# Two graph-attention layers with feed-forward and top-two expert routing

A Trainium2 kernel in Tile, and a series of changes to it. Each change is traced through the code, then its result is given.

Each of 64 batches runs as a generator, `batch_layers`: projection, attention, feed-forward, a second attention layer, router logits. The main loop advances every active generator once per `step`, lowest rank first; a positive yield moves it to the next step and a negative one back into the same step's heap, and this fixes the order of the emitted code. Routed batches send rows by indirect DMA into the regions of `xs_d`, and `expert_pair` jobs load 256 rows, transpose them (`turned`), run `hidden` and `result`, and `scatter` adds the rows to `out`. The last two batches run every expert as `dense_expert` jobs. Tiles of one tag share a fixed number of slots, and dependency groups and manual dependencies order the DMAs on `xs_d` and `out`.

## The inputs

The reference program's inputs, by name, type and shape:

~~~text
x: float32 [64, 256, 256]
adj: int32 [256, 256]
L0_gnn_W: float32 [256, 256]
L0_gnn_a: float32 [128]
L0_ffn_weight: float32 [256, 256]
L0_ffn_bias: float32 [256]
L1_gnn_W: float32 [256, 256]
L1_gnn_a: float32 [512, 1]
L1_ffn_router_w: float32 [8, 256]
L1_ffn_w1: float32 [8, 256, 256]
L1_ffn_b1: float32 [8, 256]
L1_ffn_w2: float32 [8, 256, 256]
L1_ffn_b2: float32 [8, 256]
~~~

## The kernel

This version passes the check below.

~~~python
import heapq
from contextlib import ExitStack
import concourse.bass as bass
import concourse.tile as tile
from concourse import mybir
from concourse._compat import with_exitstack
from concourse.masks import make_identity
F32 = mybir.dt.float32
I32 = mybir.dt.int32
AF = mybir.ActivationFunctionType
ALU = mybir.AluOpType
AX = mybir.AxisListType
P = 128
SLOT_ENGINES = [mybir.EngineType.SP, mybir.EngineType.PE, mybir.EngineType.DVE]
SYNC = mybir.DependencyQuery.ANY_SYNC
AFTER = mybir.DependencyInfo(mybir.DependencyClass.Sync, mybir.DependencyReason.DATA)
def rows_to_all(ap: bass.AP, n: int) -> bass.AP:
    return bass.AP(tensor=ap.tensor, offset=ap.offset, ap=[[0, P], [1, n]])
@with_exitstack
def kernel_body(
    ctx: ExitStack,
    tc: tile.TileContext,
    x: bass.AP,
    adj: bass.AP,
    w0: bass.AP,
    a0: bass.AP,
    wf: bass.AP,
    bf: bass.AP,
    w1g: bass.AP,
    a1g: bass.AP,
    router: bass.AP,
    w1: bass.AP,
    b1: bass.AP,
    w2: bass.AP,
    b2: bass.AP,
    out: bass.AP,
):
    nc = tc.nc
    B, N, D = x.shape
    E = router.shape[0]
    H = 4
    HD = D // H
    KT = D // P
    NT = N // P
    EPS = 1e-5
    SLOPE0, SLOPE1 = 0.2, 0.01
    CHUNKS = (4,) * 12 + (2,) * 6 + (1, 1)
    ROUTED = sum(CHUNKS)
    DENSE = B - ROUTED
    assert DENSE > 0
    NTC = max(CHUNKS) * NT
    PAIR = 2 * P
    CAP = ROUTED * NT * P // PAIR + 1
    ROW = D + 4
    TICKS = 3
    const = ctx.enter_context(tc.tile_pool(name="const", bufs=1))
    io = ctx.enter_context(tc.tile_pool(name="io", bufs=2))
    work = ctx.enter_context(tc.tile_pool(name="work", bufs=2))
    small = ctx.enter_context(tc.tile_pool(name="small", bufs=4))
    keep = ctx.enter_context(tc.tile_pool(name="keep", bufs=1))
    psum = ctx.enter_context(tc.tile_pool(name="psum", bufs=2, space=bass.MemoryType.PSUM))
    def bank(name, shape):
        t = psum.tile([P, 2 * D], F32, tag="bank", name=name, bufs=8)
        n = 1
        for s in shape:
            n *= s
        t = t[:, :n]
        if len(shape) == 2:
            t = t.rearrange("p (a b) -> p a b", a=shape[0])
        elif len(shape) == 3:
            t = t.rearrange("p (a b c) -> p a b c", a=shape[0], b=shape[1])
        return t
    x_rows = x.rearrange("b n d -> (b n) d")
    out_rows = out.rearrange("b n d -> (b n) d")
    def load_batch(b):
        t = io.tile([P, NT, D], F32, tag="xin", name=f"xin_{b}", bufs=6)
        nc.sync.dma_start(
            out=t, in_=x_rows[b * N : (b + 1) * N, :].rearrange("(t p) d -> p t d", p=P)
        )
        return t
    def load_blocks(b):
        t = io.tile([P, N // S, KT * S], F32, tag="xblk", name=f"xblk_{b}", bufs=3)
        for g in range(P // S):
            nc.sync.dma_start(
                out=t[g * S : (g + 1) * S],
                in_=x[b].rearrange("(c q) (g f) -> g q c f", q=S, g=P // S)[g],
            )
        return t
    S = 32
    def turned(dst, blocks):
        nc.vector.transpose(
            dst.rearrange("p k (c q) -> p k c q", q=S),
            blocks.rearrange("p c (a k) -> p k c a", k=KT),
        )
        return dst
    def by_block(ap):
        return ap.rearrange("p (a k) -> p k a", k=KT)
    AHEAD, BLOCKS_AHEAD = 3, 2
    ident = const.tile([P, P], F32, tag="ident", name="ident")
    make_identity(nc, ident)
    ones = const.tile([P, P], F32, tag="ones", name="ones")
    nc.vector.memset(ones, 1.0)
    mean_w = const.tile([P, P], F32, tag="mean_w", name="mean_w")
    nc.vector.memset(mean_w, 1.0 / D)
    mhalf = const.tile([P, 2 * NT], F32, tag="mhalf", name="mhalf")
    nc.vector.memset(mhalf, -0.5)
    adj_i = work.tile([P, NT, N], adj.dtype, tag="z", name="adj_i", bufs=6)
    nc.scalar.dma_start(out=adj_i, in_=adj.rearrange("(t p) j -> p t j", p=P))
    masks = [
        const.tile([P, NT, N], F32, tag=f"mask{layer}", name=f"mask{layer}") for layer in range(2)
    ]
    def fill_mask(layer, op):
        mf = work.tile([P, NT, N], F32, tag="xT", name=f"maskf{layer}", bufs=4)
        nc.vector.tensor_scalar(mf, adj_i, 0.0, None, op0=op)
        pm = bank("pm", [NT, N])
        for t in range(NT):
            for j in range(NT):
                nc.tensor.transpose(
                    pm[:, j, t * P : (t + 1) * P], mf[:, t, j * P : (j + 1) * P], ident
                )
        nc.vector.tensor_copy(masks[layer], pm)
    fill_mask(0, ALU.is_gt)
    def center(w, cols):
        pc = bank("pc", [cols])
        for k in range(KT):
            nc.tensor.matmul(pc, mean_w, w[:, k, :], start=(k == 0), stop=(k == KT - 1))
        for k in range(KT):
            nc.vector.tensor_sub(w[:, k, :], w[:, k, :], pc)
    def gnn_weights(w, a, heads, slope, name):
        rows = lambda w, k: (
            w.rearrange("(p k) o -> k p o", k=KT) if heads > 1
            else w.rearrange("(k p) o -> k p o", k=KT)
        )[k]
        d = D // heads
        wx = const.tile([P, KT, heads, d + 3], F32, tag=name, name=name)
        for k in range(KT):
            nc.sync.dma_start(
                out=wx[:, k, :, :d],
                in_=rows(w, k).rearrange("p (h d) -> p h d", h=heads),
            )
        av = work.tile([P, 2, d], F32, tag="e", name=name + "_a", bufs=1)
        nc.scalar.dma_start(out=av.rearrange("p s d -> p (s d)"), in_=rows_to_all(a, 2 * d))
        flat = wx.rearrange("p k h c -> p k (h c)")
        return flat, lambda: score_columns(wx, av, heads, slope, name)
    def score_columns(wx, av, heads, slope, name):
        d = D // heads
        flat = wx.rearrange("p k h c -> p k (h c)")
        prod = work.tile([P, heads, d], F32, tag="hp", name=name + "_p", bufs=1)
        for k in range(KT):
            for s, c in ((0, d + 1), (1, d)):
                nc.vector.tensor_mul(
                    prod, wx[:, k, :, :d], av[:, s : s + 1, :].to_broadcast([P, heads, d])
                )
                nc.vector.tensor_reduce(wx[:, k, :, c : c + 1], prod, AX.X, ALU.add)
            nc.vector.tensor_scalar(
                wx[:, k, :, d + 1 : d + 2], wx[:, k, :, d + 1 : d + 2], 1.0 - slope, None,
                op0=ALU.mult,
            )
            nc.vector.tensor_scalar(
                wx[:, k, :, d + 2 : d + 3], wx[:, k, :, d : d + 1], slope - 1.0, None,
                op0=ALU.mult,
            )
        center(flat, heads * (d + 3))
    wx0, prepare0 = gnn_weights(w0, a0, H, SLOPE0, "wx0")
    xblk = {0: load_blocks(0)}
    xin = {0: load_batch(0)}
    prepare0()
    wx1, prepare1 = gnn_weights(w1g, a1g, 1, SLOPE1, "wx1")
    wf_in = work.tile([P, KT, D], F32, tag="xT", name="wf_in", bufs=4)
    xblk.update({b: load_blocks(b) for b in range(1, BLOCKS_AHEAD)})
    xin.update({b: load_batch(b) for b in range(1, AHEAD)})
    nc.scalar.dma_start(out=wf_in, in_=wf.rearrange("(t p) i -> p t i", p=P))
    wfT = const.tile([P, KT, D], F32, tag="wfT", name="wfT")
    bias_f = const.tile([P, D], F32, tag="bias_f", name="bias_f")
    nc.scalar.dma_start(out=bias_f, in_=rows_to_all(bf, D))
    def prepare_f():
        pw = bank("pw", [KT, D])
        for t in range(KT):
            for k in range(KT):
                nc.tensor.transpose(
                    pw[:, k, t * P : (t + 1) * P], wf_in[:, t, k * P : (k + 1) * P], ident
                )
        nc.vector.tensor_copy(wfT, pw)
        center(wfT, D)
        nc.vector.tensor_scalar(bias_f, bias_f, -1.0, None, op0=ALU.add)
    r_in = work.tile([E, D], F32, tag="x1b", name="r_in", bufs=1)
    nc.scalar.dma_start(out=r_in, in_=router)
    rT = const.tile([P, KT, E], F32, tag="rT", name="rT")
    def prepare_r():
        pr = bank("pr", [KT, E])
        for k in range(KT):
            nc.tensor.transpose(pr[:, k, :], by_block(r_in)[:, k], ident[:E, :E])
        nc.vector.tensor_copy(rT, pr)
    C_B1, WROW = KT * D, KT * D + 64
    WBUFS, XBUFS, YBUFS = 7, 5, 9
    wpack = tc.dram_tile([E, P, WROW], F32, name="wpack")
    w2s = const.tile([P, E, KT * D], F32, tag="w2s", name="w2s")
    b2s = const.tile([P, E, D], F32, tag="b2s", name="b2s")
    def pack_expert(e):
        wt = io.tile([P, WROW], F32, tag="we", name=f"wt_{e}", bufs=WBUFS)
        nc.vector.memset(wt[:, C_B1:], 0.0)
        nc.sync.dma_start(
            out=wt[:, :C_B1].rearrange("p (k f) -> p k f", k=KT),
            in_=w1[e].rearrange("(p k) f -> p k f", p=P),
        )
        nc.sync.dma_start(
            out=wt[:, C_B1 : C_B1 + KT], in_=b1[e].rearrange("(t p) -> p t", p=P)
        )
        nc.sync.dma_start(
            out=w2s[:, e, :].rearrange("p (k f) -> p k f", k=KT),
            in_=w2[e].rearrange("(k p) f -> p k f", p=P),
        )
        nc.sync.dma_start(out=b2s[:, e, :], in_=rows_to_all(b2[e], D))
        yield 90
        nc.sync.dma_start(out=wpack[e], in_=wt)
    xs_d = tc.dram_tile([(E * CAP + 1) * PAIR, ROW], F32, name="xs")
    fill = const.tile([P, 2, ROW], F32, tag="fill", name="fill")
    nc.gpsimd.memset(fill, 0.0)
    nc.gpsimd.iota(
        fill[:, :, D : D + 1].bitcast(I32), pattern=[[1, 2], [1, 1]], base=(B - 1) * N,
        channel_multiplier=2,
    )
    nc.vector.memset(fill[:, :, D + 1 : D + 2], -1.0)
    based = []
    def fill_spare():
        nc.sync.dma_start(
            out=xs_d[E * CAP * PAIR :, :].rearrange("(p t) c -> p t c", t=2), in_=fill
        )
        d = nc.sync.dma_start(
            out=out_rows[(B - 1) * N :, :].rearrange("(p t) c -> p t c", t=2), in_=fill[:, :, :D]
        )
        tc.add_to_no_dep_group("out", d.ins)
        based.append(d.ins)
        yield 90
    def once(work):
        work()
        return
        yield
    setup = [
        lambda work=work: once(work)
        for work in (prepare_f, prepare1, lambda: fill_mask(1, ALU.not_equal), prepare_r)
    ]
    setup += [lambda e=e: pack_expert(e) for e in range(E)] + [fill_spare]
    tri = const.tile([P, P], F32, tag="tri", name="tri")
    nc.gpsimd.memset(tri, 0.0)
    nc.gpsimd.affine_select(
        out=tri, in_=tri, pattern=[[1, P]], base=0, channel_multiplier=-1,
        compare_op=ALU.is_gt, fill=-1.0,
    )
    def iota(shape, pattern, base, by_partition, name):
        t = const.tile([P] + shape, F32, tag=name, name=name)
        nc.gpsimd.iota(
            t, pattern=pattern, base=base, channel_multiplier=by_partition,
            allow_small_or_imprecise_dtypes=True,
        )
        return t
    JOBS = 2 * E
    em8 = iota([E], [[1, E]], -E, 0, "em8")
    jrow = iota([JOBS], [[1, JOBS]], 0, 0, "jrow")
    region = iota([E], [[CAP, E]], 0, 0, "region")
    scan_mask = const.tile([P, E, NTC], F32, tag="scan_mask", name="scan_mask")
    nc.vector.memset(scan_mask, 1.0)
    nc.vector.memset(scan_mask[:, :, 0:1], 0.0)
    half_done = []
    def norm_stats(src):
        stats = small.tile([P, NT, 6], F32, tag="stats", name="stats")
        if half_done:
            mv, rstd = half_done[0]
            at = NT
        else:
            mv = small.tile([P, 2 * NT, 2], F32, tag="mv", name="mv", bufs=4)
            rstd = small.tile([P, 2 * NT], F32, tag="rstd", name="rstd", bufs=5)
            half_done.append((mv, rstd))
            at = 0
        for t in range(NT):
            nc.vector.bn_stats(stats[:, t, :], src[:, t, :])
            nc.vector.bn_aggr(mv[:, at + t, :], stats[:, t, :])
        if at:
            finish_norms(2 * NT)
        return mv[:, at : at + NT, :], rstd[:, at : at + NT]
    def finish_norms(n):
        mv, rstd = half_done.pop()
        nc.gpsimd.tensor_scalar_add(rstd[:, :n], mv[:, :n, 1], EPS)
        nc.gpsimd.tensor_tensor(rstd[:, :n], rstd[:, :n], mhalf[:, :n], ALU.pow)
    def transposed(src, tag="xT", bufs=4, blocks=False):
        pt = bank("pt", [KT, N])
        for t in range(NT):
            for k in range(KT):
                nc.tensor.transpose(
                    pt[:, k, t * P : (t + 1) * P],
                    by_block(src[:, t, :])[:, k] if blocks else src[:, t, k * P : (k + 1) * P],
                    ident,
                )
        dst = work.tile([P, KT, N], F32, tag=tag, name="xT", bufs=bufs)
        nc.scalar.copy(dst, pt)
        return dst
    def projected(xT, wx, heads, rstd):
        d = D // heads
        pqs = []
        for t in range(NT):
            pq = bank("pq", [heads, d + 3])
            for k in range(KT):
                nc.tensor.matmul(
                    pq.rearrange("p h c -> p (h c)"), xT[:, k, t * P : (t + 1) * P], wx[:, k, :],
                    start=(k == 0), stop=(k == KT - 1),
                )
            pqs.append(pq)
        q = work.tile([P, NT, heads, d + 3], F32, tag=f"q{heads}", name="q",
                       bufs=3 if heads > 1 else 2)
        for t, pq in enumerate(pqs):
            nc.scalar.activation(
                q[:, t, :, d:], pq[:, :, d:], AF.Exp, scale=rstd[:, t : t + 1]
            )
        return q, pqs
    def scaled(q, pqs, heads, rstd):
        d = D // heads
        for t, pq in enumerate(pqs):
            nc.vector.scalar_tensor_tensor(
                q[:, t, :, :d], pq[:, :, :d], rstd[:, t : t + 1],
                q[:, t, :, d : d + 1].to_broadcast([P, heads, d]), op0=ALU.mult, op1=ALU.mult,
            )
    q1s = []
    for i in range(2):
        t = keep.tile([P, NT, D + 1], F32, tag=f"q1_{i}", name=f"q1_{i}")
        nc.gpsimd.memset(t[:, :, D:], 1.0)
        q1s.append(t)
    def projected1(xT, rstd, b):
        q = q1s[b % 2]
        pqs = []
        for t in range(NT):
            pq = bank("pq", [D + 3])
            for k in range(KT):
                nc.tensor.matmul(
                    pq, xT[:, k, t * P : (t + 1) * P], wx1[:, k, :],
                    start=(k == 0), stop=(k == KT - 1),
                )
            pqs.append(pq)
        ex = small.tile([P, NT, 3], F32, tag="ex1", name="ex1")
        for t, pq in enumerate(pqs):
            nc.scalar.activation(ex[:, t, :], pq[:, D:], AF.Exp, scale=rstd[:, t : t + 1])
            nc.scalar.activation(
                q[:, t, :D], pq[:, :D], AF.Copy, scale=rstd[:, t : t + 1]
            )
        me = work.tile([P, NT, N], F32, tag="me", name="me", bufs=1)
        for j in range(NT):
            nc.scalar.activation(me[:, j, :], masks[1][:, j, :], AF.Copy, scale=ex[:, j, 0:1])
        return q, ex, me
    def scores1(ex, me):
        pd = bank("pd", [N])
        for t in range(NT):
            nc.tensor.transpose(
                pd[:, t * P : (t + 1) * P], ex[:, t, 1:2].to_broadcast([P, P]), ident
            )
        z = work.tile([P, NT, N], F32, tag="z", name="z", bufs=6)
        for j in range(NT):
            nc.vector.scalar_tensor_tensor(
                z[:, j, :], pd, ex[:, j, 2:3], me[:, j, :], op0=ALU.max, op1=ALU.mult
            )
        return z
    def scores(q, heads, hs, mask, probs):
        d = D // heads
        pd = bank("pd", [len(hs), N])
        for i, h in enumerate(hs):
            for t in range(NT):
                nc.tensor.transpose(
                    pd[:, i, t * P : (t + 1) * P],
                    q[:, t, h, d + 1 : d + 2].to_broadcast([P, P]), ident,
                )
        for i, h in enumerate(hs):
            z = work.tile([P, NT, N], F32, tag="z", name="z", bufs=6)
            for j in range(NT):
                nc.vector.scalar_tensor_tensor(
                    z[:, j, :], pd[:, i, :], q[:, j, h, d + 2 : d + 3], mask[:, j, :],
                    op0=ALU.max, op1=ALU.mult,
                )
            probs.append(z)
    def attended(q, heads, probs):
        d = D // heads
        pvs = []
        for t in range(NT):
            pv = bank("pv", [heads, d + 1])
            for h, z in enumerate(probs):
                for j in range(NT):
                    nc.tensor.matmul(
                        pv[:, h, :], z[:, j, t * P : (t + 1) * P], q[:, j, h, : d + 1],
                        start=(j == 0), stop=(j == NT - 1),
                    )
            pvs.append(pv)
        rinv = small.tile([P, NT, heads], F32, tag=f"rinv{heads}", name="rinv")
        for t, pv in enumerate(pvs):
            nc.vector.reciprocal(rinv[:, t, :, None], pv[:, :, d : d + 1])
        return pvs, rinv
    def batch_layers(b, c0, xng, lg):
        xb = xblk.pop(b)
        if b + BLOCKS_AHEAD < B:
            xblk[b + BLOCKS_AHEAD] = load_blocks(b + BLOCKS_AHEAD)
        xT = turned(work.tile([P, KT, N], F32, tag="xT", name="xT", bufs=4), xb)
        yield 40
        x0 = xin.pop(b)
        if b + AHEAD < B:
            xin[b + AHEAD] = load_batch(b + AHEAD)
        _, rstd = norm_stats(x0)
        yield 20
        q, pqs = projected(xT, wx0, H, rstd)
        yield -28
        scaled(q, pqs, H, rstd)
        yield 10
        probs = []
        scores(q, H, range(0, 2), masks[0], probs)
        yield 10
        scores(q, H, range(2, 4), masks[0], probs)
        yield 50
        pvs, rinv = attended(q, H, probs)
        hp = work.tile([P, NT, D], F32, tag="hp", name="hp", bufs=1)
        for t, pv in enumerate(pvs):
            nc.vector.tensor_tensor(
                hp[:, t, :].rearrange("p (h d) -> p h d", h=H), pv[:, :, :HD],
                rinv[:, t, :, None].to_broadcast([P, H, HD]), ALU.mult,
            )
        yield 5
        ex = work.tile([P, NT, D], F32, tag="e", name="e", bufs=1)
        nc.scalar.activation(ex, hp, AF.Exp)
        x1 = work.tile([P, NT, D], F32, tag="x1", name="x1", bufs=1)
        nc.vector.scalar_tensor_tensor(x1, hp, 0.0, x0, op0=ALU.max, op1=ALU.add)
        nc.vector.scalar_tensor_tensor(x1, ex, 1.0, x1, op0=ALU.min, op1=ALU.add)
        x1b = work.tile([P, NT, D], F32, tag="x1b", name="x1b", bufs=1)
        nc.vector.tensor_add(x1b, x1, bias_f[:, None, :].to_broadcast([P, NT, D]))
        yield 30
        _, rstd = norm_stats(x1)
        xT = transposed(x1)
        yield 70
        pf = bank("pf", [NT, D])
        for t in range(NT):
            for k in range(KT):
                nc.tensor.matmul(
                    pf[:, t, :], xT[:, k, t * P : (t + 1) * P], wfT[:, k, :],
                    start=(k == 0), stop=(k == KT - 1),
                )
        x2 = work.tile([P, NT, D], F32, tag="x2", name="x2", bufs=4)
        for t in range(NT):
            nc.vector.scalar_tensor_tensor(
                x2[:, t, :], pf[:, t, :], rstd[:, t : t + 1], x1b[:, t, :],
                op0=ALU.mult, op1=ALU.add,
            )
        _, rstd = norm_stats(x2)
        yield 60
        xT = transposed(x2)
        yield 20
        q, ex, me = projected1(xT, rstd, b)
        yield 25
        z = scores1(ex, me)
        yield 40
        pvs, rinv = attended(q[:, :, None, :], 1, [z])
        yield 5
        rel = work.tile([P, NT, D], F32, tag="rel", name="rel", bufs=1)
        for t, pv in enumerate(pvs):
            nc.scalar.activation(
                rel[:, t, :], pv[:, 0, :D], AF.Relu, scale=rinv[:, t, :]
            )
        yield 60
        nc.vector.tensor_add(x2, x2, rel)
        mv, rstd = norm_stats(x2)
        yield 15
        by = small.tile([P, 2, NT], F32, tag="by", name="by")
        nc.vector.scalar_tensor_tensor(
            by[:, 0], mv[:, :, 0], -1.0, rstd, op0=ALU.mult, op1=ALU.mult
        )
        nc.vector.tensor_scalar(by[:, 1], rstd, 1.0, None, op0=ALU.add)
        yield 50
        xe = keep.tile([P, NT, ROW], F32, tag="xng", name="xng", bufs=XNG)
        dense = b >= ROUTED
        base = work.tile([P, NT, D], F32, tag="dbase" if dense else "base", name="base")
        for t in range(NT):
            nc.scalar.activation(
                xe[:, t, :D], x2[:, t, :], AF.Identity, bias=by[:, 0, t : t + 1],
                scale=rstd[:, t : t + 1],
            )
        for t in range(NT):
            nc.scalar.activation(
                base[:, t, :], x2[:, t, :], AF.Identity, bias=by[:, 0, t : t + 1],
                scale=by[:, 1, t : t + 1],
            )
        nc.gpsimd.iota(
            xe[:, :, D : D + 1].bitcast(I32), pattern=[[P, NT], [1, 1]], base=b * N,
            channel_multiplier=1,
        )
        xng.append(xe)
        yield 55
        if not dense:
            d = nc.sync.dma_start(
                out=out_rows[b * N : (b + 1) * N, :].rearrange("(t p) d -> p t d", p=P), in_=base
            )
            tc.declare_no_dep(
                d.ins, query=SYNC, group="out", reason="no row is added to before its chunk has been sent"
            )
            tc.add_to_no_dep_group("out", d.ins)
            based.append(d.ins)
            nc.sync.nop()
        xT = transposed(xe[:, :, :D], *(("xTd", DENSE) if dense else ()), blocks=True)
        yield 35
        pl = bank("pl", [NT, E])
        for t in range(NT):
            for k in range(KT):
                nc.tensor.matmul(
                    pl[:, t, :], xT[:, k, t * P : (t + 1) * P], rT[:, k, :],
                    start=(k == 0), stop=(k == KT - 1),
                )
        nc.vector.tensor_copy(lg[:, c0 : c0 + NT, :], pl)
        if dense:
            dense_batch[b] = dict(base=base, xT=xT)
    XNG = 8
    dense_batch = {}
    def whole(out, in_):
        big = 1.5 * 2.0**23
        nc.vector.tensor_scalar(out, in_, big, None, op0=ALU.add)
        nc.vector.tensor_scalar(out, out, -big, None, op0=ALU.add)
    def chunk_tile(shape, name, c, bufs=2, dt=F32):
        return keep.tile([P] + shape, dt, tag=name, name=f"{name}_{c}", bufs=bufs)
    def top_two(c, nt, lg, first):
        rt = lambda shape, name: chunk_tile(shape, name, c)
        vec, tt = nc.vector, nc.vector.tensor_tensor
        emb = em8[:, None, :].to_broadcast([P, nt, E])
        ohs, tops, lcur = rt([2, nt, E], "ohs"), [], lg
        for k in range(2):
            top = rt([nt], f"top{k}")
            vec.tensor_reduce(top, lcur, AX.X, ALU.max)
            eq = rt([nt, E], "eq")
            tt(eq, lcur, top[:, :, None].to_broadcast([P, nt, E]), ALU.is_equal)
            tt(eq, eq, emb, ALU.mult)
            least = rt([nt], "least") if k else first
            vec.tensor_reduce(least, eq, AX.X, ALU.min)
            oh = ohs[:, k]
            tt(oh, emb, least[:, :, None].to_broadcast([P, nt, E]), ALU.is_equal)
            if k == 0:
                lcur = rt([nt, E], "l2")
                vec.scalar_tensor_tensor(lcur, oh, -3.0e38, lg, op0=ALU.mult, op1=ALU.add)
            tops.append(top)
        ed = rt([nt], "ed")
        tt(ed, tops[1], tops[0], ALU.subtract)
        return ohs, ed
    def two_weights(less, second, ed):
        nc.vector.tensor_scalar(less, ed, 1.0, None, op0=ALU.add)
        nc.vector.reciprocal(less, less)
        nc.vector.tensor_tensor(second, ed, less, ALU.mult)
        nc.vector.tensor_tensor(less, less, second, ALU.subtract)
    rows = [keep.tile([P, E], F32, tag="rows", name="rows")]
    nc.vector.tensor_scalar(rows[0], region, float(PAIR), None, op0=ALU.mult)
    used = keep.tile([P, E], F32, tag="used", name="used")
    nc.vector.tensor_copy(used, region)
    shift = keep.tile([P, E + 1], F32, tag="shift", name="shift")
    nc.vector.memset(shift, float(E * CAP))
    def allot(c, n, last):
        rt = lambda shape, name, bufs=2, dt=F32: chunk_tile(shape, name, c, bufs, dt)
        vec, tt = nc.vector, nc.vector.tensor_tensor
        full = rt([E], "full")
        vec.tensor_scalar(
            full, rows[0], 1.0 / PAIR, ((PAIR - 1.0 if last else 0.0) - (PAIR - 1.0) / 2) / PAIR,
            op0=ALU.mult, op1=ALU.add,
        )
        whole(full, full)
        wait = rt([E], "wait")
        tt(wait, full, used, ALU.subtract)
        ends = rt([E], "ends")
        vec.tensor_tensor_scan(ends, ones[:, :E], wait, 0.0, ALU.mult, ALU.add)
        start = rt([E], "start")
        tt(start, ends, wait, ALU.subtract)
        tt(shift[:, :E], used, start, ALU.subtract)
        took = rt([E], "took")
        vec.tensor_scalar(took, start, -1.0, float(n), op0=ALU.mult, op1=ALU.add)
        vec.scalar_tensor_tensor(took, took, 0.0, wait, op0=ALU.max, op1=ALU.min)
        tt(used, used, took, ALU.add)
        step = rt([E], "step")
        tt(step, shift[:, 1:], shift[:, :E], ALU.subtract)
        yield
        past = rt([n, E], "past")
        tt(
            past, ends[:, None, :].to_broadcast([P, n, E]),
            jrow[:, :n, None].to_broadcast([P, n, E]), ALU.is_le,
        )
        ef = rt([n], "ef", 8)
        vec.tensor_reduce(ef, past, AX.X, ALU.add)
        ids = rt([2, n], "ids", 8, I32)
        vec.tensor_scalar(ids[:, 0], ef, float(E - 1), None, op0=ALU.min)
        vec.tensor_scalar(ef, ef, float(E - 1), float(-E), op0=ALU.min, op1=ALU.add)
        tt(past, past, step[:, None, :].to_broadcast([P, n, E]), ALU.mult)
        pair_of = rt([n], "pair_of")
        vec.tensor_reduce(pair_of, past, AX.X, ALU.add)
        vec.scalar_tensor_tensor(
            pair_of, pair_of, shift[:, 0:1], jrow[:, :n], op0=ALU.add, op1=ALU.add
        )
        vec.tensor_scalar(ids[:, 1], pair_of, float(E * CAP), None, op0=ALU.min)
        yield ids, ef
    WHY = "counts of at most E (E - 1 at most), and a pair of the regions or the spare one"
    GROUP = 8
    def expert_pair(j, n, ids, ef, regs, needs):
        i = j % GROUP
        upto = min(j - i + GROUP, n)
        if i == 0:
            _, regs["e"] = nc.values_load_multi_w_load_instructions(
                ids[0:1, 0, j:upto], engines=[mybir.EngineType.SP], min_val=0, max_val=E - 1,
                skip_runtime_bounds_check_because=WHY,
            )
            _, regs["t"] = nc.values_load_multi_w_load_instructions(
                ids[0:1, 1, j:upto], engines=[mybir.EngineType.SP], min_val=0, max_val=E * CAP,
                skip_runtime_bounds_check_because=WHY,
            )
        e_sp, t_sp = regs["e"][i], regs["t"][i]
        xr = io.tile([P, PAIR // S, KT * S], F32, tag="xr", name="xr", bufs=XBUFS)
        loads = [
            nc.sync.dma_start(
                out=xr[g * S : (g + 1) * S],
                in_=xs_d.rearrange("(t c q) f -> t q c f", c=PAIR // S, q=S)[
                    bass.ds(t_sp, 1), :, :, g * KT * S : (g + 1) * KT * S
                ].rearrange("t q c f -> (t q) c f"),
            )
            for g in range(P // S)
        ]
        xt = small.tile([P, 2, ROW - D], F32, tag="xt", name="xt", bufs=14)
        loads.append(
            nc.sync.dma_start(
                out=xt,
                in_=xs_d.rearrange("(t k p) c -> t p k c", p=P, k=2)[
                    bass.ds(t_sp, 1), :, :, D:
                ].rearrange("t p k c -> (t p) k c"),
            )
        )
        for load in loads:
            tc.add_to_no_dep_group("rows", load.ins)
            for name in needs:
                tc.add_manual_dep(
                    load.ins, name, AFTER, reason="any sent row may lie in the pair"
                )
        yield 90
        we = io.tile([P, WROW], F32, tag="we", name="we", bufs=WBUFS)
        nc.sync.dma_start(
            out=we, in_=wpack[bass.ds(e_sp, 1), :, :].rearrange("e p c -> (e p) c")
        )
        yield 95 if more else 75
        xT = turned(work.tile([P, KT, PAIR], F32, tag="sT", name="sT", bufs=3), xr)
        w = small.tile([P, 2], F32, tag="w", name="w", bufs=12)
        yield 30
        yield 30
        hT = hidden(xT, we)
        yield -65
        nc.vector.scalar_tensor_tensor(
            w[:, :, None], xt[:, :, 1:2], ef[:, j : j + 1], xt[:, :, 2:3],
            op0=ALU.is_equal, op1=ALU.mult,
        )
        nc.vector.tensor_tensor(w[:, :, None], w[:, :, None], xt[:, :, 3:4], ALU.add)
        yield 80
        if ("x", j - i) not in regs:
            _, regs["x", j - i] = nc.values_load_multi_w_load_instructions(
                ids[0:1, 0, j - i : upto], engines=[mybir.EngineType.PE, mybir.EngineType.DVE],
                min_val=0, max_val=E - 1, skip_runtime_bounds_check_because=WHY,
            )
        y = result(hT, bass.ds(regs["x", j - i][i], 1))
        yield 2
        for t in range(2):
            nc.scalar.activation(y[:, t, :], y[:, t, :], AF.Copy, scale=w[:, t : t + 1])
        scatters.append((y, xt))
    def hidden(xT, we):
        ph = bank("ph", [KT, PAIR])
        for f in range(KT):
            for k in range(KT):
                nc.tensor.matmul(
                    ph[:, f, :], we[:, k * D + f * P : k * D + (f + 1) * P], xT[:, k, :],
                    start=(k == 0), stop=(k == KT - 1),
                )
        hT = work.tile([P, KT, PAIR], F32, tag="hT", name="hT", bufs=5)
        for f in range(KT):
            nc.scalar.activation(
                hT[:, f, :], ph[:, f, :], AF.Gelu, bias=we[:, C_B1 + f : C_B1 + f + 1]
            )
        return hT
    def product(hT, e):
        py = bank("py", [2, D])
        for t in range(2):
            for f in range(KT):
                nc.tensor.matmul(
                    py[:, t, :], hT[:, f, t * P : (t + 1) * P],
                    w2s[:, e, f * D : (f + 1) * D].rearrange("p e c -> p (e c)"),
                    start=(f == 0), stop=(f == KT - 1),
                )
        return py
    def result(hT, e):
        py = product(hT, e)
        y = io.tile([P, 2, D], F32, tag="y", name="y", bufs=YBUFS)
        nc.vector.tensor_add(y, py, b2s[:, e, :].to_broadcast([P, 2, D]))
        return y
    scatters, added = [], []
    def scatter():
        y, xt = scatters.pop(0)
        before = added[-2:] + based
        based.clear()
        for t in range(2):
            d = nc.gpsimd.indirect_dma_start(
                out=out_rows, out_offset=bass.IndirectOffsetOnAxis(
                    ap=xt[:, t, 0:1].bitcast(I32), axis=0
                ),
                in_=y[:, t, :], in_offset=None, compute_op=ALU.add,
            )
            nc.gpsimd.nop()
            tc.declare_no_dep(
                d.ins, query=SYNC, group="out", keep=before,
                reason="the rows of a pair are all different",
            )
            for ins in before:
                tc.add_manual_dep(d.ins, ins.name, AFTER, reason="added to before")
            tc.add_to_no_dep_group("out", d.ins)
            added.append(d.ins)
    def dense_expert(b, e):
        own = dense_batch[b]
        yield 90
        we = io.tile([P, WROW], F32, tag="we", name="we", bufs=WBUFS)
        nc.sync.dma_start(out=we, in_=wpack[e])
        yield 40
        yield 30
        hT = hidden(own["xT"], we)
        yield 80
        py = product(hT, slice(e, e + 1))
        for t in range(NT):
            for add in (py[:, t, :], b2s[:, e, :]):
                nc.vector.scalar_tensor_tensor(
                    own["base"][:, t, :], add, own["w"][:, t, e : e + 1],
                    own["base"][:, t, :], op0=ALU.mult, op1=ALU.add,
                )
        if e == E - 1:
            yield 99
            while b == B - 1 and (scatters or len(added) < 2 * PAIRS):
                yield 99
            d = nc.sync.dma_start(
                out=out_rows[b * N : (b + 1) * N, :].rearrange("(t p) d -> p t d", p=P),
                in_=own["base"],
            )
            before = added[-2:] + based if b == B - 1 else []
            tc.declare_no_dep(
                d.ins, query=SYNC, group="out", keep=before,
                reason="no row is added to here, or every add is in their chain",
            )
            for ins in before:
                tc.add_manual_dep(d.ins, ins.name, AFTER, reason="filling rows were added here")
            tc.add_to_no_dep_group("out", d.ins)
            nc.sync.nop()
    active = []
    waiting, dense_jobs = [], []
    sent = []
    def begin(job, rank):
        active.append([rank, len(order), job])
        order.append(job)
    order, order_steps = [], []
    def send(xe, at):
        d = nc.gpsimd.indirect_dma_start(
            out=xs_d[: E * CAP * PAIR, :],
            out_offset=bass.IndirectOffsetOnAxis(ap=at, axis=0), in_=xe, in_offset=None,
        )
        tc.declare_no_dep(
            d.ins, query=SYNC, group="rows", reason="sent rows are all different, and none is in a full pair"
        )
        tc.add_to_no_dep_group("rows", d.ins)
        sent.append(d.ins.name)
        nc.gpsimd.nop()
    def later(rank, *phases):
        yield rank
        while more and order_steps[-1] % TICKS not in phases:
            yield rank
    def route(c, row0, nt, n, last, xng, lg):
        rt = lambda shape, name, bufs=2, dt=F32: chunk_tile(shape, name, c, bufs, dt)
        vec, tt = nc.vector, nc.vector.tensor_tensor
        yield -90
        tail = rt([nt, 3], "tail")
        ohs, ed = top_two(c, nt, lg, tail[:, :, 0])
        m = rt([E, nt], "m")
        tt(m.rearrange("p e t -> p t e"), ohs[:, 0], ohs[:, 1], ALU.add)
        spread = nt == NTC
        yield from later(90, *((0,) if spread else (1, 2)))
        mf = m.rearrange("p e t -> p (e t)")
        pp = bank("pp", [2, E, nt])
        nc.tensor.matmul(pp[:, 0].rearrange("p e t -> p (e t)"), tri, mf, start=True, stop=True)
        nc.tensor.matmul(pp[:, 1].rearrange("p e t -> p (e t)"), ones, mf, start=True, stop=True)
        both = rt([2, E, nt], "both")
        vec.tensor_copy(both, pp)
        pre, tot = both[:, 0], both[:, 1]
        nc.scalar.activation(ed, ed, AF.Exp)
        tt(tot[:, :, 0], tot[:, :, 0], rows[0], ALU.add)
        run = rt([E, nt], "run")
        if nt == NTC:
            vec.tensor_tensor_scan(
                run.rearrange("p e t -> p (e t)"), scan_mask.rearrange("p e t -> p (e t)"),
                tot.rearrange("p e t -> p (e t)"), 0.0, ALU.mult, ALU.add,
            )
        else:
            for e in range(E):
                vec.tensor_tensor_scan(
                    run[:, e, :], ones[:, :nt], tot[:, e, :], 0.0, ALU.mult, ALU.add
                )
        rows[0] = run[:, :, nt - 1]
        tt(pre, pre, run, ALU.add)
        if spread:
            yield from later(90, 2)
        tt(
            ohs, ohs, pre.rearrange("p e t -> p t e")[:, None].to_broadcast([P, 2, nt, E]),
            ALU.mult,
        )
        posf = rt([2, nt], "posf")
        vec.tensor_reduce(posf, ohs, AX.X, ALU.add)
        pos = rt([2, nt], "pos", 4, I32)
        vec.tensor_copy(pos, posf)
        yield from later(90, *((0,) if spread else (1, 2)))
        two_weights(tail[:, :, 1], tail[:, :, 2], ed)
        for i, xe in enumerate(xng):
            vec.tensor_copy(xe[:, :, D + 1 :], tail[:, i * NT : (i + 1) * NT, :])
        parts = allot(c, n, False)
        if n and not spread:
            next(parts)
            ids, ef = next(parts)
        if last:
            ends_at = rt([E], "ends_at", 2, I32)
            vec.tensor_copy(ends_at, rows[0])
        yield from later(95, 1, 2)
        mark = len(sent)
        for t in range(nt):
            for k in range(2):
                send(xng[t // NT][:, t % NT, :], pos[:, k, t : t + 1])
            if n and spread and t in (1, 3):
                ids, ef = next(parts) or (None, None)
            if c < 2:
                if t % 2:
                    yield 95
            elif not last:
                yield from later(95, 1, 2)
            elif t % 2:
                yield 95
        needs = sent[mark:]
        if n:
            regs = {}
            waiting.extend(
                lambda j=j: expert_pair(j, n, ids, ef, regs, needs) for j in range(n)
            )
        if last:
            parts = allot(c + 1, FLUSH, True)
            next(parts)
            ids2, ef2 = next(parts)
            _, ends_sp = nc.values_load_multi_w_load_instructions(
                ends_at[0:1, :], engines=[mybir.EngineType.SP], min_val=0,
                max_val=(E * CAP - 1) * PAIR, skip_runtime_bounds_check_because="rows of a region",
            )
            filled = []
            for e in range(E):
                d = nc.sync.dma_start(
                    out=xs_d[bass.ds(ends_sp[e], PAIR), :].rearrange("(p t) c -> p t c", t=2),
                    in_=fill,
                )
                tc.declare_no_dep(
                    d.ins, query=SYNC, group="rows", reason="filling rows lie behind an expert's last row"
                )
                tc.add_to_no_dep_group("rows", d.ins)
                filled.append(d.ins.name)
                nc.sync.nop()
            yield 95
            regs2 = {}
            waiting.extend(
                lambda j=j: expert_pair(j, FLUSH, ids2, ef2, regs2, filled)
                for j in range(FLUSH)
            )
    def route_dense(b, lg):
        c = len(CHUNKS) + 1 + b - ROUTED
        ohs, ed = top_two(c, NT, lg, chunk_tile([NT], "first", c))
        yield 75
        nc.scalar.activation(ed, ed, AF.Exp)
        two = chunk_tile([2, NT], "two", c)
        two_weights(two[:, 0], two[:, 1], ed)
        nc.vector.tensor_tensor(two[:, 0], two[:, 0], two[:, 1], ALU.add)
        w = chunk_tile([NT, E], "wd", c, DENSE)
        nc.vector.tensor_tensor(
            ohs, ohs, two[:, :, :, None].to_broadcast([P, 2, NT, E]), ALU.mult
        )
        nc.vector.tensor_tensor(w, ohs[:, 0], ohs[:, 1], ALU.add)
        dense_batch[b]["w"] = w
        dense_jobs.extend(lambda e=e: dense_expert(b, e) for e in range(E))
    FLUSH = 2 * (E - 1)
    PAIRS = ROUTED * NT + E - 1
    def jobs():
        b = done = taken = 0
        for c, nb in enumerate(CHUNKS + (1,) * DENSE):
            nt = nb * NT
            lg = keep.tile([P, nt, E], F32, tag="lg", name=f"lg_{c}", bufs=7)
            xng = []
            row0 = b * N
            done += nt
            n = max(done - (E - 1) - taken, 0) if b < ROUTED else 0
            taken += n
            for i in range(nb):
                def job(b=b, c=c, i=i, nb=nb, nt=nt, n=n, lg=lg, xng=xng, row0=row0):
                    yield from batch_layers(b, i * NT, xng, lg)
                    if i == nb - 1:
                        if b >= ROUTED:
                            yield 65
                            yield from route_dense(b, lg)
                        else:
                            yield from route(c, row0, nt, n, b == ROUTED - 1, xng, lg)
                yield job()
                b += 1
    batches = jobs()
    step, more, credit = 2, True, 0.0
    DRAIN_AT = TICKS * (B - 16)
    SETUP_AT = 3
    with tc.manual_schedule():
        while more or active or waiting or dense_jobs or scatters:
            phase = step % TICKS
            if phase == 2 and more:
                nxt = next(batches, None)
                more = nxt is not None
                if more:
                    begin(nxt, 25)
            if step >= SETUP_AT and setup:
                begin(setup.pop(0)(), 90)
            if phase == 1:
                credit = min(credit + (2.0 if step < DRAIN_AT else 3.0), 3.0)
                while waiting and credit >= 1.0:
                    credit -= 1.0
                    begin(waiting.pop(0)(), 90)
            if phase == 2:
                for _ in range(2):
                    if dense_jobs:
                        begin(dense_jobs.pop(0)(), 90)
            if scatters:
                def one():
                    scatter()
                    return
                    yield
                begin(one(), 97)
            order_steps.append(step)
            queue = [(a[0], a[1], a) for a in active]
            heapq.heapify(queue)
            while queue:
                *_, entry = heapq.heappop(queue)
                entry[0] = next(entry[2], None)
                if entry[0] is not None and entry[0] < 0:
                    entry[0] = -entry[0]
                    heapq.heappush(queue, (entry[0], entry[1], entry))
            if half_done:
                finish_norms(NT)
            active[:] = [a for a in active if a[0] is not None]
            step += 1
_INS = [
    "x", "adj", "L0_gnn_W", "L0_gnn_a", "L0_ffn_weight", "L0_ffn_bias", "L1_gnn_W", "L1_gnn_a",
    "L1_ffn_router_w", "L1_ffn_w1", "L1_ffn_b1", "L1_ffn_w2", "L1_ffn_b2",
]
_OUTS = [((64, 256, 256), "float32")]
def kernel(**inputs):
    import numpy as _np
    import concourse.bacc as _bacc
    import concourse.tile as _tile
    from concourse import mybir as _mybir
    from concourse.bass_utils import run_bass_kernel_spmd as _run
    nc = _bacc.Bacc("TRN2", target_bir_lowering=False, num_devices=1)
    arrays, args = {}, []
    for name in _INS:
        a = _np.ascontiguousarray(inputs[name])
        arrays[f"in_{name}_dram"] = a
        args.append(
            nc.dram_tensor(
                f"in_{name}_dram", a.shape, _mybir.dt.from_np(a.dtype), kind="ExternalInput"
            ).ap()
        )
    for i, (shape, dtype) in enumerate(_OUTS):
        dt = _mybir.dt.from_np(_np.dtype(dtype))
        args.append(nc.dram_tensor(f"out_{i}_dram", shape, dt, kind="ExternalOutput").ap())
    with _tile.TileContext(nc) as tc:
        kernel_body(tc, *args)
    r = _run(nc, [arrays], core_ids=[0])
    got = tuple(r.results[0][f"out_{i}_dram"] for i in range(len(_OUTS)))
    return got[0]
~~~

## The check

Each version is built for the chip and then run in the instruction-level simulator with its race detector on. The run must end, and the outputs must be finite and agree with the reference within bounds. A version can fail by a data race (a PSUM bank conflict among them), a semaphore race, a deadlock, NaN or inf, wrong values, a read of memory that it has not written, or a refusal by the build. The simulator fills memory that was never written with NaN and refuses most reads of bytes that still belong to an earlier tile. Tile gives a tile its slot at its first write; tiles of one tag take their slots in the order in which the code first writes them, while other ready work may be reordered; a deadlock over slots is found when the kernel is built.

## Change 1, to the kernel above

~~~diff
--- before.py
+++ after.py
@@ -615,7 +615,7 @@
             )
             for g in range(P // S)
         ]
-        xt = small.tile([P, 2, ROW - D], F32, tag="xt", name="xt", bufs=14)
+        xt = small.tile([P, 2, ROW - D], F32, tag="xt", name="xt", bufs=12)
         loads.append(
             nc.sync.dma_start(
                 out=xt,
@@ -635,9 +635,9 @@
         nc.sync.dma_start(
             out=we, in_=wpack[bass.ds(e_sp, 1), :, :].rearrange("e p c -> (e p) c")
         )
-        yield 95 if more else 75
+        yield 95
         xT = turned(work.tile([P, KT, PAIR], F32, tag="sT", name="sT", bufs=3), xr)
-        w = small.tile([P, 2], F32, tag="w", name="w", bufs=12)
+        w = small.tile([P, 2], F32, tag="w", name="w", bufs=8)
         yield 30
         yield 30
         hT = hidden(xT, we)
@@ -648,12 +648,12 @@
         )
         nc.vector.tensor_tensor(w[:, :, None], w[:, :, None], xt[:, :, 3:4], ALU.add)
         yield 80
-        if ("x", j - i) not in regs:
-            _, regs["x", j - i] = nc.values_load_multi_w_load_instructions(
-                ids[0:1, 0, j - i : upto], engines=[mybir.EngineType.PE, mybir.EngineType.DVE],
+        if i == 0:
+            _, regs["x"] = nc.values_load_multi_w_load_instructions(
+                ids[0:1, 0, j:upto], engines=[mybir.EngineType.PE, mybir.EngineType.DVE],
                 min_val=0, max_val=E - 1, skip_runtime_bounds_check_because=WHY,
             )
-        y = result(hT, bass.ds(regs["x", j - i][i], 1))
+        y = result(hT, bass.ds(regs["x"][i], 1))
         yield 2
         for t in range(2):
             nc.scalar.activation(y[:, t, :], y[:, t, :], AF.Copy, scale=w[:, t : t + 1])
~~~

The change cuts the `xt` buffers to 12 and the `w` buffers to 8, makes one yield of `expert_pair` always 95, and keeps the PE and DVE registers under the single key `regs["x"]`, loaded when `i == 0`. Two things are to be checked: whether every pair reads `regs["x"]` while it holds its own group, and whether 12 `xt` slots cover all pairs not yet scattered.

The pairs of one chunk share a `regs` dictionary, and `n` never exceeds `nt`, at most 8, so a chunk is one group. Only the flush can put several groups in one dictionary. Every pair passes the same stages: begun at step s, it loads `we` at s+1, runs `turned` at s+2, `hidden` at s+4, `result` at s+5 and the scaling at s+6. Equal ranks are popped by `len(order)`, so no pair passes an earlier one. Pair 8 replaces `regs["x"]` in its own `result` stage, after pair 7 has used it.

`credit` is capped at 3.0, so a phase-1 step begins at most three pairs. They write `xt` at s, enter `scatters` at s+6, and are scattered at s+7, s+8 and s+9 with rank 97. At s+9 three new pairs write `xt` at rank 90, ahead of that last scatter: 1 + 3 + 3 + 3 = 10 tiles for 12 slots. `w` is written at s+4 and last read at s+6, before the next writes at s+7: three tiles for 8 slots. Rank 95 leaves `turned` in step s+2, before `hidden`.

Verdict: it passes the check.

Result: the version passed the check.

## Change 2, to the kernel above

~~~diff
--- before.py
+++ after.py
@@ -630,16 +630,19 @@
                 tc.add_manual_dep(
                     load.ins, name, AFTER, reason="any sent row may lie in the pair"
                 )
-        yield 90
+        quick = step >= QUIET
+        if not quick:
+            yield 90
         we = io.tile([P, WROW], F32, tag="we", name="we", bufs=WBUFS)
         nc.sync.dma_start(
             out=we, in_=wpack[bass.ds(e_sp, 1), :, :].rearrange("e p c -> (e p) c")
         )
-        yield 95 if more else 75
+        yield 40 if quick else 95 if more else 75
         xT = turned(work.tile([P, KT, PAIR], F32, tag="sT", name="sT", bufs=3), xr)
         w = small.tile([P, 2], F32, tag="w", name="w", bufs=12)
-        yield 30
-        yield 30
+        if not quick:
+            yield 30
+            yield 30
         hT = hidden(xT, we)
         yield -65
         nc.vector.scalar_tensor_tensor(
@@ -647,14 +650,14 @@
             op0=ALU.is_equal, op1=ALU.mult,
         )
         nc.vector.tensor_tensor(w[:, :, None], w[:, :, None], xt[:, :, 3:4], ALU.add)
-        yield 80
+        yield 10 if quick else 80
         if ("x", j - i) not in regs:
             _, regs["x", j - i] = nc.values_load_multi_w_load_instructions(
                 ids[0:1, 0, j - i : upto], engines=[mybir.EngineType.PE, mybir.EngineType.DVE],
                 min_val=0, max_val=E - 1, skip_runtime_bounds_check_because=WHY,
             )
         y = result(hT, bass.ds(regs["x", j - i][i], 1))
-        yield 2
+        yield -15 if quick else 2
         for t in range(2):
             nc.scalar.activation(y[:, t, :], y[:, t, :], AF.Copy, scale=w[:, t : t + 1])
         scatters.append((y, xt))
@@ -713,10 +716,12 @@
         yield 90
         we = io.tile([P, WROW], F32, tag="we", name="we", bufs=WBUFS)
         nc.sync.dma_start(out=we, in_=wpack[e])
-        yield 40
-        yield 30
+        quick = step >= QUIET
+        if not quick:
+            yield 40
+        yield 35
         hT = hidden(own["xT"], we)
-        yield 80
+        yield 17 if quick else 80
         py = product(hT, slice(e, e + 1))
         for t in range(NT):
             for add in (py[:, t, :], b2s[:, e, :]):
@@ -903,6 +908,7 @@
     batches = jobs()
     step, more, credit = 2, True, 0.0
     DRAIN_AT = TICKS * (B - 16)
+    QUIET = TICKS * B + 19
     SETUP_AT = 3
     with tc.manual_schedule():
         while more or active or waiting or dense_jobs or scatters:
@@ -914,6 +920,12 @@
                     begin(nxt, 25)
             if step >= SETUP_AT and setup:
                 begin(setup.pop(0)(), 90)
+            if step >= QUIET:
+                if waiting and len(scatters) < 3:
+                    begin(waiting.pop(0)(), 90)
+                if dense_jobs:
+                    begin(dense_jobs.pop(0)(), 90)
+                phase = None
             if phase == 1:
                 credit = min(credit + (2.0 if step < DRAIN_AT else 3.0), 3.0)
                 while waiting and credit >= 1.0:
~~~

From step `QUIET` the change begins up to one pair and one dense expert each step, and gives both fewer yields and other ranks. Two things are to be checked: whether the three `sT` slots are freed by `hidden` before a pair begun later needs one, and whether the five `hT` slots suffice where quick pairs meet pairs and dense experts begun before `QUIET`.

`QUIET` is 3 * 64 + 19 = 211. The last burst, P1 to P3, begins at 208; it transposes at 210 and runs `hidden` at 212, rank 30. A quick pair runs `turned` and `hidden` in one go at rank 40. The first, Q1, begins at 211 and reaches this at 212, after P1 to P3 have read their `sT` tiles. The `sT` slots hold.

Batch 62 fills `dense_jobs` at 208, so 209 (phase 2) begins D0 and D1, whose `hidden` runs at 212, rank 35. Step 212 thus writes `hT` for P1, P2, P3, D0, D1 and then Q1: a sixth tile for five slots. The five are read only by `product` at 213, rank 80, while Q1's `result` stands at 213, rank 10.

The `py` tiles share tag `bank`, and Q1's is first in code. So P1's `product` waits for Q1's `py`, that for Q1's `hT`, and that for a slot which P1's or a like `product` must free. Later jobs' `we` loads, with Q1's own, fill their seven slots behind this circle.

Verdict: it deadlocks.

Result: the version deadlocked.

~~~text
DeadlockException: Deadlock detected!
Tile hT_19567 (needed by I-19568, InstActivation from kernel.py::674) is waiting for a slot of tag 'hT' (without tag= or offset=, a tile's tag is its name) of pool 'work' (bufs=5); all of that tag's slots are held by hT_19524, hT_19532, hT_19540, hT_19548, hT_19556.
Tile we_19819 (needed by I-19820, InstDMACopy from kernel.py::718) is waiting for a slot of tag 'we' (without tag= or offset=, a tile's tag is its name) of pool 'io' (bufs=7); all of that tag's slots are held by we_19509, we_19578, we_19654, we_19663, we_19709, we_19728, we_19777.
If the tiles on a line above must be live at the same time, raise bufs= for their tag or give some of them another tag.
  line 981, in kernel: with _tile.TileContext(nc) as tc:
~~~

## Change 3, to the kernel above

~~~diff
--- before.py
+++ after.py
@@ -902,8 +902,8 @@
                 b += 1
     batches = jobs()
     step, more, credit = 2, True, 0.0
-    DRAIN_AT = TICKS * (B - 16)
-    SETUP_AT = 3
+    DRAIN_AT, QUIET = TICKS * (B - 4), TICKS * B + 17
+    SETUP_AT = 4
     with tc.manual_schedule():
         while more or active or waiting or dense_jobs or scatters:
             phase = step % TICKS
@@ -914,15 +914,16 @@
                     begin(nxt, 25)
             if step >= SETUP_AT and setup:
                 begin(setup.pop(0)(), 90)
-            if phase == 1:
-                credit = min(credit + (2.0 if step < DRAIN_AT else 3.0), 3.0)
+            if step >= QUIET:
+                if waiting and len(scatters) < 3:
+                    begin(waiting.pop(0)(), 90)
+            elif phase == 1:
+                credit = min(credit + 3.0, 2.0 if step < DRAIN_AT else 3.0)
                 while waiting and credit >= 1.0:
                     credit -= 1.0
                     begin(waiting.pop(0)(), 90)
-            if phase == 2:
-                for _ in range(2):
-                    if dense_jobs:
-                        begin(dense_jobs.pop(0)(), 90)
+            if dense_jobs and step % DENSE == 0:
+                begin(dense_jobs.pop(0)(), 90)
             if scatters:
                 def one():
                     scatter()
@@ -934,6 +935,8 @@
             heapq.heapify(queue)
             while queue:
                 *_, entry = heapq.heappop(queue)
+                if half_done and entry[0] > 75:
+                    finish_norms(NT)
                 entry[0] = next(entry[2], None)
                 if entry[0] is not None and entry[0] < 0:
                     entry[0] = -entry[0]
~~~

The change moves `DRAIN_AT` and `SETUP_AT` later, changes the credit rule, paces pairs and dense experts anew, and may call `finish_norms(NT)` inside the queue loop. Two things are to be checked: whether `wf_in`, `wx1_a` and `r_in` give up their shared slots before the first batch needs them, and whether each `rstd` is finished exactly once before its first reader.

`setup` gives one job per step from 4: `prepare_f` at 4, `prepare1` at 5, the second mask at 6, `prepare_r` at 7. Batch 0 begins at step 2. `wf_in` is the second `xT` tile; batches 0 and 1 write the third and fourth at 2 and 5, so four slots suffice until `wf_in` is read at 4. `wx1_a` (tag `e`) is last read at 5 and `r_in` (tag `x1b`) at 7; batch 0 writes `ex` and `x1b` at step 8. Both single slots are free.

`norm_stats` runs at ranks 30, 40, 60 and 70. Ranks pop in rising order and negative yields only raise them, so none follows an entry above 75. `finish_norms` pops `half_done`, so its three call sites exclude one another. Every reader of `rstd` runs in a later step.

A burst begins at most three pairs. At 209 `scatters` holds three, so the first paced pair begins at 210 and transposes at 212, rank 75, after the last burst's `hidden` at rank 30. Dense experts begin on even steps, leaving at most four `hT` tiles live.

Verdict: it passes the check.

Result: the version passed the check.

## Change 4, to the kernel above

~~~diff
--- before.py
+++ after.py
@@ -630,7 +630,9 @@
                 tc.add_manual_dep(
                     load.ins, name, AFTER, reason="any sent row may lie in the pair"
                 )
-        yield 90
+        quick = step >= QUIET
+        if not quick:
+            yield 90
         we = io.tile([P, WROW], F32, tag="we", name="we", bufs=WBUFS)
         nc.sync.dma_start(
             out=we, in_=wpack[bass.ds(e_sp, 1), :, :].rearrange("e p c -> (e p) c")
@@ -647,14 +649,14 @@
             op0=ALU.is_equal, op1=ALU.mult,
         )
         nc.vector.tensor_tensor(w[:, :, None], w[:, :, None], xt[:, :, 3:4], ALU.add)
-        yield 80
+        yield 10 if quick else 80
         if ("x", j - i) not in regs:
             _, regs["x", j - i] = nc.values_load_multi_w_load_instructions(
                 ids[0:1, 0, j - i : upto], engines=[mybir.EngineType.PE, mybir.EngineType.DVE],
                 min_val=0, max_val=E - 1, skip_runtime_bounds_check_because=WHY,
             )
         y = result(hT, bass.ds(regs["x", j - i][i], 1))
-        yield 2
+        yield -15 if quick else 2
         for t in range(2):
             nc.scalar.activation(y[:, t, :], y[:, t, :], AF.Copy, scale=w[:, t : t + 1])
         scatters.append((y, xt))
@@ -713,10 +715,12 @@
         yield 90
         we = io.tile([P, WROW], F32, tag="we", name="we", bufs=WBUFS)
         nc.sync.dma_start(out=we, in_=wpack[e])
-        yield 40
-        yield 30
+        quick = step >= QUIET
+        if not quick:
+            yield 40
+        yield 35
         hT = hidden(own["xT"], we)
-        yield 80
+        yield 17 if quick else 80
         py = product(hT, slice(e, e + 1))
         for t in range(NT):
             for add in (py[:, t, :], b2s[:, e, :]):
@@ -903,6 +907,7 @@
     batches = jobs()
     step, more, credit = 2, True, 0.0
     DRAIN_AT = TICKS * (B - 16)
+    QUIET = TICKS * B + 17
     SETUP_AT = 3
     with tc.manual_schedule():
         while more or active or waiting or dense_jobs or scatters:
@@ -914,6 +919,12 @@
                     begin(nxt, 25)
             if step >= SETUP_AT and setup:
                 begin(setup.pop(0)(), 90)
+            if step >= QUIET:
+                if waiting and len(scatters) < 3:
+                    begin(waiting.pop(0)(), 90)
+                if dense_jobs:
+                    begin(dense_jobs.pop(0)(), 90)
+                phase = None
             if phase == 1:
                 credit = min(credit + (2.0 if step < DRAIN_AT else 3.0), 3.0)
                 while waiting and credit >= 1.0:
~~~

From step `QUIET` the change begins up to one pair and one dense expert each step, loads `we` at once for a pair, and runs `result` and `product` at lower ranks. Two things are to be checked: whether the seven `we` slots cover all loads not yet read by `hidden`, and whether the five `hT` slots suffice when quick jobs overtake pairs begun before `QUIET`.

`QUIET` is 209. The last burst, P1 to P3, begins at 208. At 209 `scatters` holds three, so quick pairs Q1 and Q2 begin at 210 and 211; dense experts D0, D1, D2 begin at 209, 210, 211. `we` is loaded for P1 to P3 at 209, D0 and Q1 at 210, D1 and Q2 at 211. D0's `hidden` at 211 comes before that step's loads, so six are live; step 212 reads P1 to P3 and D1. Seven slots cover this.

`hT`: at 212 D0's `product` (rank 17) precedes P1 to P3 (30) and D1 (35), giving four. At 213 D1's `product` precedes Q1 (30) and D2 (35), giving five, and P1 to P3 free theirs at rank 80. At 214 ranks 10 and 17 free Q1 and D2 before Q2 writes. Five is the peak.

Q1's transpose at 211, rank 75, is a fourth `sT` and waits for P1's `hidden` at 212. Ahead of that the tensor engine has only D0's `product`, whose `hT` was written at 211, rank 35. Nothing P1 needs lies behind Q1's transpose.

Verdict: it passes the check.

Result: the version passed the check.

## Change 5, on top of change 4

~~~diff
--- before.py
+++ after.py
@@ -637,11 +637,12 @@
         nc.sync.dma_start(
             out=we, in_=wpack[bass.ds(e_sp, 1), :, :].rearrange("e p c -> (e p) c")
         )
-        yield 95 if more else 75
+        yield 20 if quick else 95 if more else 75
         xT = turned(work.tile([P, KT, PAIR], F32, tag="sT", name="sT", bufs=3), xr)
         w = small.tile([P, 2], F32, tag="w", name="w", bufs=12)
-        yield 30
-        yield 30
+        if not quick:
+            yield 30
+            yield 30
         hT = hidden(xT, we)
         yield -65
         nc.vector.scalar_tensor_tensor(
@@ -920,10 +921,9 @@
             if step >= SETUP_AT and setup:
                 begin(setup.pop(0)(), 90)
             if step >= QUIET:
-                if waiting and len(scatters) < 3:
-                    begin(waiting.pop(0)(), 90)
-                if dense_jobs:
-                    begin(dense_jobs.pop(0)(), 90)
+                for jobs_left in (waiting, dense_jobs):
+                    if jobs_left:
+                        begin(jobs_left.pop(0)(), 90)
                 phase = None
             if phase == 1:
                 credit = min(credit + (2.0 if step < DRAIN_AT else 3.0), 3.0)
~~~

The change lets quick pairs transpose and run `hidden` one step after their loads, at rank 20, and drops the `len(scatters) < 3` limit on beginning pairs. Two things are to be checked: whether the three `sT` slots can be freed in code order when quick pairs pass pairs begun before `QUIET`, and whether the `xt` and `y` slots cover every pair awaiting `scatter`.

`QUIET` is 209. P1 to P3 begin at 208, run `turned` at 210, rank 75, and `hidden` at 212, rank 30. A quick pair loads in its first step and runs `turned` and `hidden` in the next at rank 20. Q1, begun at 209, does both at 210 ahead of P1 to P3 and gives its slot back. P1 to P3 then hold all three `sT` slots. Q2, begun at 210, needs a fourth at 211, rank 20.

Only `hidden` of P1 to P3 frees a slot. Its `ph` is a `bank` tile, and Q2's `ph`, written at 211, is earlier in code; tiles of one tag are first written in that order. Q2's `ph` reads Q2's `sT`, so the circle closes. P1 to P3, D0, Q2, D1 and Q3 keep seven `we` slots, and D2's load in `dense_expert` is the eighth.

After 208 nine pairs are unscattered. Each step adds one at rank 90 and scatters one at rank 97: ten for 14 `xt` slots. The pair begun a step earlier has no `y`, so eight at most need nine slots. These hold; the `sT` circle remains.

Verdict: it deadlocks.

Result: the version deadlocked.

~~~text
DeadlockException: Deadlock detected!
Tile sT_19540 (needed by I-19541, InstStreamTranspose from kernel.py::91) is waiting for a slot of tag 'sT' (without tag= or offset=, a tile's tag is its name) of pool 'work' (bufs=3); all of that tag's slots are held by sT_19456, sT_19459, sT_19462.
Tile we_19669 (needed by I-19670, InstDMACopy from kernel.py::718) is waiting for a slot of tag 'we' (without tag= or offset=, a tile's tag is its name) of pool 'io' (bufs=7); all of that tag's slots are held by we_19399, we_19401, we_19403, we_19496, we_19505, we_19571, we_19590.
If the tiles on a line above must be live at the same time, raise bufs= for their tag or give some of them another tag.
  line 980, in kernel: with _tile.TileContext(nc) as tc:
~~~

## Change 6, on top of change 4

~~~diff
--- before.py
+++ after.py
@@ -637,11 +637,12 @@
         nc.sync.dma_start(
             out=we, in_=wpack[bass.ds(e_sp, 1), :, :].rearrange("e p c -> (e p) c")
         )
-        yield 95 if more else 75
+        yield 20 if quick else 95 if more else 75
         xT = turned(work.tile([P, KT, PAIR], F32, tag="sT", name="sT", bufs=3), xr)
         w = small.tile([P, 2], F32, tag="w", name="w", bufs=12)
-        yield 30
-        yield 30
+        if not quick:
+            yield 30
+            yield 30
         hT = hidden(xT, we)
         yield -65
         nc.vector.scalar_tensor_tensor(
~~~

The change lets a quick pair resume at rank 20 one step after its loads and run `turned` and `hidden` there without the two yields between them. Two things are to be checked: whether the `("x", j - i)` registers are loaded correctly whichever pair of a group arrives first, and whether the three `sT` slots can be freed in code order around pairs begun before `QUIET`.

The key `("x", j - i)` is the first index of a group, and `upto` is `min(j - i + GROUP, n)`. Whichever pair arrives first loads the whole slice `ids[0:1, 0, j - i : upto]`, and each pair takes element `i`. Overtaking inside a group does no harm.

`QUIET` is 209. P1 to P3, begun at 208, transpose at 210, rank 75, and run `hidden` at 212, rank 30, so from 210 they hold all three `sT` slots. At 209 `scatters` holds three, so the first quick pair, Q1, begins at 210. At 211, rank 20, it runs `turned` and `hidden` together and needs a fourth `sT`.

A slot comes free only through `hidden` of P1 to P3. Their `ph` tiles have tag `bank`, and Q1's `ph` at 211 precedes them in code, so it must be written first. Its matmuls read Q1's `sT`, which waits for the slot: the circle is closed. The `we` tiles of P1 to P3, D0, Q1, D1 and Q2 stay held, seven of seven, so D2's load in `dense_expert` waits too.

Verdict: it deadlocks.

Result: the version deadlocked.

~~~text
DeadlockException: Deadlock detected!
Tile sT_19499 (needed by I-19500, InstStreamTranspose from kernel.py::91) is waiting for a slot of tag 'sT' (without tag= or offset=, a tile's tag is its name) of pool 'work' (bufs=3); all of that tag's slots are held by sT_19434, sT_19437, sT_19440.
Tile we_19628 (needed by I-19629, InstDMACopy from kernel.py::718) is waiting for a slot of tag 'we' (without tag= or offset=, a tile's tag is its name) of pool 'io' (bufs=7); all of that tag's slots are held by we_19399, we_19401, we_19403, we_19474, we_19483, we_19530, we_19539.
If the tiles on a line above must be live at the same time, raise bufs= for their tag or give some of them another tag.
  line 981, in kernel: with _tile.TileContext(nc) as tc:
~~~

## Change 7, to the kernel above

~~~diff
--- before.py
+++ after.py
@@ -564,37 +564,38 @@
         vec.tensor_tensor_scan(ends, ones[:, :E], wait, 0.0, ALU.mult, ALU.add)
         start = rt([E], "start")
         tt(start, ends, wait, ALU.subtract)
-        tt(shift[:, :E], used, start, ALU.subtract)
+        shift = rt([E + 1], "shift")
+        tt(shift[:, :E], region, used, ALU.add)
+        tt(shift[:, :E], shift[:, :E], start, ALU.subtract)
+        vec.memset(shift[:, E : E + 1], float(E * CAP))
         took = rt([E], "took")
         vec.tensor_scalar(took, start, -1.0, float(n), op0=ALU.mult, op1=ALU.add)
         vec.scalar_tensor_tensor(took, took, 0.0, wait, op0=ALU.max, op1=ALU.min)
         tt(used, used, took, ALU.add)
-        step = rt([E], "step")
-        tt(step, shift[:, 1:], shift[:, :E], ALU.subtract)
         yield
-        past = rt([n, E], "past")
-        tt(
-            past, ends[:, None, :].to_broadcast([P, n, E]),
-            jrow[:, :n, None].to_broadcast([P, n, E]), ALU.is_le,
-        )
+        past = rt([n, E + 1], "past")
+        jb = jrow[:, :n, None].to_broadcast([P, n, E])
+        tt(past[:, :, 1:], ends[:, None, :].to_broadcast([P, n, E]), jb, ALU.is_le)
+        vec.memset(past[:, :, 0:1], 1.0)
         ef = rt([n], "ef", 8)
-        vec.tensor_reduce(ef, past, AX.X, ALU.add)
+        vec.tensor_reduce(ef, past[:, :, 1:], AX.X, ALU.add)
+        vec.tensor_scalar(ef, ef, float(E - 1), None, op0=ALU.min)
+        mine = rt([n, E + 1], "mine")
+        tt(mine[:, :, :E], past[:, :, :E], past[:, :, 1:], ALU.subtract)
+        vec.tensor_copy(mine[:, :, E : E + 1], past[:, :, E : E + 1])
+        tt(mine, mine, shift[:, None, :].to_broadcast([P, n, E + 1]), ALU.mult)
+        pair_of = rt([n], "pair_of")
+        vec.tensor_reduce(pair_of, mine, AX.X, ALU.add)
         ids = rt([2, n], "ids", 8, I32)
-        vec.tensor_scalar(ids[:, 0], ef, float(E - 1), None, op0=ALU.min)
-        vec.tensor_scalar(ef, ef, float(E - 1), float(-E), op0=ALU.min, op1=ALU.add)
-        tt(past, past, step[:, None, :].to_broadcast([P, n, E]), ALU.mult)
-        pair_of = rt([n], "pair_of")
-        vec.tensor_reduce(pair_of, past, AX.X, ALU.add)
-        vec.scalar_tensor_tensor(
-            pair_of, pair_of, shift[:, 0:1], jrow[:, :n], op0=ALU.add, op1=ALU.add
-        )
+        vec.tensor_copy(ids[:, 0], ef)
+        tt(pair_of, pair_of, jrow[:, :n], ALU.add)
         vec.tensor_scalar(ids[:, 1], pair_of, float(E * CAP), None, op0=ALU.min)
         yield ids, ef
     WHY = "counts of at most E (E - 1 at most), and a pair of the regions or the spare one"
     GROUP = 8
     def expert_pair(j, n, ids, ef, regs, needs):
         i = j % GROUP
-        upto = min(j - i + GROUP, n)
+        upto = min(j + GROUP, n)
         if i == 0:
             _, regs["e"] = nc.values_load_multi_w_load_instructions(
                 ids[0:1, 0, j:upto], engines=[mybir.EngineType.SP], min_val=0, max_val=E - 1,
~~~

The change rewrites `allot` to build `shift` per call from `region`, `used` and `start`, to select each job's shift by a mask, and to derive `ids` from `ef`; it also changes `upto`. Two things are to be checked: whether `region + used - start` counts each region's base once, and whether `ef` uses the expert numbering that `expert_pair` compares with `xt[:, :, 1:2]`.

`used` starts as a copy of `region`, and `rows[0]` as `region` times `PAIR`, so `used` already carries each expert's base. `region + used - start` adds e * `CAP` a second time, and `ids[:, 1]` would name a wrong pair for every expert above 0.

`em8` runs from -E to -1, so `first`, which reaches `xt[:, :, 1:2]`, is expert minus E. The new `ef` stays between 0 and E - 1, `ALU.is_equal` never holds, and every row would take its second weight.

Both faults would show only once a built kernel runs. A third place is met while the code is still being traced. `shift` exists already: `keep.tile([P, E + 1], F32, tag="shift", name="shift")` takes the pool's `bufs=1`. The new `rt([E + 1], "shift")` goes through `chunk_tile` to the same pool `keep` and the same tag with `bufs=2`. One tag has one set of slots, so the two counts clash. The first `next(parts)` in `route` reaches that line, and the build refuses it.

Verdict: the build refuses it.

Result: the version was refused by the build.

~~~text
AssertionError: In a pool, same tags must have the same bufs, align_bytes and offset, but bufs 2 != 1 or align_bytes 32 != 32 or offset None != None for shift
  line 826, in route: ids, ef = next(parts) or (None, None)
  line 567, in allot: shift = rt([E + 1], "shift")
  line 553, in <lambda>: rt = lambda shape, name, bufs=2, dt=F32: chunk_tile(shape, name, c, bufs, dt)
  line 518, in chunk_tile: return keep.tile([P] + shape, dt, tag=name, name=f"{name}_{c}", bufs=bufs)
~~~

## Change 8, to the kernel above

~~~diff
--- before.py
+++ after.py
@@ -903,6 +903,7 @@
     batches = jobs()
     step, more, credit = 2, True, 0.0
     DRAIN_AT = TICKS * (B - 16)
+    QUIET = TICKS * B + 17
     SETUP_AT = 3
     with tc.manual_schedule():
         while more or active or waiting or dense_jobs or scatters:
@@ -914,6 +915,11 @@
                     begin(nxt, 25)
             if step >= SETUP_AT and setup:
                 begin(setup.pop(0)(), 90)
+            if step >= QUIET:
+                for jobs_left in (waiting, dense_jobs):
+                    if jobs_left:
+                        begin(jobs_left.pop(0)(), 90)
+                phase = None
             if phase == 1:
                 credit = min(credit + (2.0 if step < DRAIN_AT else 3.0), 3.0)
                 while waiting and credit >= 1.0:
~~~

From step `QUIET` the change begins up to one pair and one dense expert each step in place of the phased bursts, leaving their yields as they were. Two things are to be checked: whether the five `hT` slots are freed without a cycle when pairs and dense experts overlap, and whether the three `sT` slots serve the new pairs behind the last burst.

`QUIET` is 209, and each step from there begins one pair (Q1 at 209, Q2 at 210) and one dense expert (D0, D1). P1 to P3 begin at 208. P1 to P3 and D0 write `hT` at 212, rank 30; Q1 and D1 follow at 213, rank 30. D1's is a sixth tile for five slots, and P1's `result` comes at 213, rank 80. That `result` reads an `hT` written at 212 and needs no ScalarE work behind D1's activation; D1's own `ph` is already written. So P1's matmuls run and free the slot. From 214 two pairs and two experts are live: four.

`sT`: P1 to P3 transpose at 210. Q1 at 211, rank 75, is a fourth and waits for P1's `hidden` at 212, rank 30. No matmul stands between the two in code; P1's `we` came at 209, and the adds that free the older `py` banks stand at 210. VectorE queues are strict FIFO by the Trainium skill's page "PSUM — Partial Sum Buffer", yet nothing P1's `hidden` needs is behind Q1's transpose. Later, each `hidden` precedes the transpose two pairs on, so two slots are in use. At 211 the `we` tiles of P1 to P3, D0, Q1, D1 and Q2 fill all seven slots, and step 212 reads four of them before it loads more.

Verdict: it passes the check.

Result: the version passed the check.
